# A change to a kernel

A Trainium2 kernel in raw Bass. Each change is traced through the code before it is run; then its result is given, and at the end why.

## The kernel

This version passes the check below.

~~~python
import concourse.bass as bass
from concourse import mybir
from contextlib import ExitStack
FP32 = mybir.dt.float32
FP32R = mybir.dt.float32r
INT32 = mybir.dt.int32
ALU = mybir.AluOpType
ACT = mybir.ActivationFunctionType
P = 128
B = 512
D = 128
F = 27
FP = 32
NCTX = 16
NPAIR = F * (F - 1) // 2
H1, H2 = 512, 256
J1, J2 = H1 // P, H2 // P
NL = F - 1
CH = B // P
NS = 4
NQ = P // NS
GB = 2
GRAM_M = 32 * (NS - 1) + F - 1
GF = 4
N_PICK = 8
PICK_LOW = 4
SPLIT = 15
TABLE_ROWS = 1250
IDS_PARTS = [(0, 1), (1, 3), (3, N_PICK)]
RING = 10
SPLITS = 3
ROW_CHUNKS = 3
ACT_HOT = 2
KT = 3
LOW = range(1, SPLIT)
HIGH = range(SPLIT, F)
LOW_STEPS = (len(LOW) + 3) // 4
HIGH_ROWS = [SPLIT + KT * g + KT - 1 for g in range(4)]
def high_place(n):
    return divmod(n - SPLIT, KT)
def low_place(n):
    return (n - 1) % 4, (n - 1) // 4
def pack_free_rows():
    free = [[32 - HIGH_ROWS[g], 32 * g + HIGH_ROWS[g], t] for g in range(4) for t in range(KT)]
    slots = {}
    for n in reversed(LOW):
        room = min((f for f in free if f[0] >= n), key=lambda f: f[0])
        slots[n] = (room[1], room[2])
        room[0] -= n
        room[1] += n
    ctx, row = [], 0
    for room in sorted(free, key=lambda f: -f[0]):
        k = min(room[0], NCTX - row)
        if k > 0:
            ctx.append((row, k, room[1], room[2]))
            row += k
    return slots, ctx
LOW_AT, CTX_AT = pack_free_rows()
def plan_features(rows):
    order = sorted(range(F), key=lambda f: (rows[f], f))
    picked, gathered = sorted(order[:N_PICK]), sorted(order[N_PICK:])
    n_low = SPLIT - PICK_LOW
    return picked[:PICK_LOW] + gathered[:n_low] + gathered[n_low:] + picked[PICK_LOW:]
PICK_POS = list(range(PICK_LOW)) + list(range(F - N_PICK + PICK_LOW, F))
GATHER_POS = range(PICK_LOW, F - N_PICK + PICK_LOW)
LOW_GROUPS = [range(a, min(a + GF, SPLIT)) for a in range(PICK_LOW, SPLIT, GF)]
GROUPS = LOW_GROUPS + [range(a, min(a + GF, GATHER_POS[-1] + 1)) for a in range(SPLIT, GATHER_POS[-1] + 1, GF)]
QSTEP = 8
QB = QSTEP // GB
MOVED = CH - 2
GRAMS = [(c, q0) for c in range(CH) for q0 in range(0, NQ, QSTEP)]
GRAMS_OF_CHUNK = NQ // QSTEP
def turns(chunk, first=0, end=len(GROUPS)):
    return [("turn", chunk, k) for k in range(first, end)]
def grams(chunk, first=0, end=GRAMS_OF_CHUNK):
    return [("gram", chunk * GRAMS_OF_CHUNK + i) for i in range(first, end)]
def weave(*runs):
    return [step for run in runs for step in run]
def picks(first, end):
    return [("pick", i) for i in range(first, end)]
STEPS = weave(
    picks(0, 4), turns(0, 0, 1), picks(4, 5), turns(0, 1, 3), picks(5, 6), turns(0, 3, 4), picks(6, 7), turns(0, 4),
    picks(7, N_PICK),
    grams(0, 0, 2), turns(1, 0, 1), grams(0, 2, 3), turns(1, 1, 3), grams(0, 3, 4), turns(1, 3),
    grams(1), [("layer1", 0)], turns(2, 0, 2), [("layer2", 0)], turns(2, 2, 3), [("layer3", 0)], turns(2, 3),
    grams(2, 0, 2), [("layer1", 1)], grams(2, 2, 3), [("layer2", 1)], grams(2, 3), [("layer3", 1)], turns(3, 0, 2),
    [("layer1", 2)], turns(3, 2, 3), [("layer2", 2)], turns(3, 3, 4), [("layer3", 2)], turns(3, 4),
    grams(3), [("layer1", 3), ("layer2", 3), ("layer3", 3)])
FILLS = [s for s in STEPS if s[0] in ("pick", "turn")]
def on_act(step):
    return step[0] == "pick" or step[2] % 2 == 1
def evicted(step):
    return sum(1 for s in FILLS[:FILLS.index(step) + 1] if on_act(s) == on_act(step))
def turned_at(step):
    return sum(1 for s in FILLS[:FILLS.index(step) + 1] if s[0] == "turn")
def build(nc, ids, ids_t, tables, feature, ctx_t, w1, w1_low, b1, w2, b2, w3, out):
    with ExitStack() as stack:
        def sbuf(name, shape, dt=FP32):
            return stack.enter_context(nc.sbuf_tensor(name, shape, dt))
        def psum(name, shape):
            return stack.enter_context(nc.psum_tensor(name, shape, FP32))
        def sem(name):
            return stack.enter_context(nc.semaphore(name))
        picked = [tables[feature[pos]] for pos in PICK_POS]
        blocks = [-(-t.shape[0] // P) for t in picked]
        parts = [t.shape[0] // b for t, b in zip(picked, blocks)]
        assert all(p * b == t.shape[0] for p, b, t in zip(parts, blocks, picked))
        first_block = [sum(blocks[:i]) for i in range(N_PICK + 1)]
        max_blocks = max(blocks)
        spread = P - 16
        idx = sbuf("idx", [P, CH, F], INT32)
        ids_all = sbuf("ids_all", [P, N_PICK, B], INT32)
        row_of = {b: sbuf(f"row_of_{b}", [P, b]) for b in sorted(set(blocks))}
        minus_row = {b: sbuf(f"minus_row_{b}", [P, b]) for b in sorted(set(blocks))}
        table = sbuf("table", [P, 2, max_blocks, D])
        table_hi = sbuf("table_hi", [P, SPLITS, max_blocks, D], FP32R)
        table_lo = sbuf("table_lo", [P, SPLITS, max_blocks, D], FP32R)
        hot = sbuf("hot", [P, RING, B], FP32R)
        distance = sbuf("distance", [P, ACT_HOT, B])
        ident = sbuf("ident", [P, P])
        rows = sbuf("rows", [P, ROW_CHUNKS, len(GATHER_POS), D])
        emb = sbuf("emb", [P, CH, NQ, NS, FP])
        z = sbuf("z", [P, KT, B])
        z_low = sbuf("z_low", [P, LOW_STEPS, B])
        w1s = sbuf("w1s", [P, KT, H1])
        w2s = sbuf("w2s", [P, J1, H2])
        w3s = sbuf("w3s", [P, J2])
        b1s = sbuf("b1s", [P, J1])
        b2s = sbuf("b2s", [P, J2])
        h1 = sbuf("h1", [P, 2, J1, P])
        h2 = sbuf("h2", [P, 2, J2, P])
        y = sbuf("y", [1, B])
        turn_bank = [psum(f"turn_bank_{i}", [P, GF, P]) for i in range(2)]
        gram = psum("gram", [P, 2 * GB, 512])
        hidden = [psum(f"hidden_{i}", [P, 4, P]) for i in range(2)]
        low_w1 = table[:, :, :, :].rearrange("p a b d -> p (a b d)")[:, 0:LOW_STEPS * H1]
        ids_in = sem("ids_in")
        ids_all_in = [sem(f"ids_all_in_{part}") for part in range(len(IDS_PARTS))]
        table_in = [sem(f"table_in_{i}") for i in range(2)]
        gathered = [[sem(f"gathered_{c}_{k}") for k in range(len(GROUPS))] for c in range(CH)]
        rows_numbered = sem("rows_numbered")
        rows_negated = sem("rows_negated")
        ident_zeroed = sem("ident_zeroed")
        ident_made = sem("ident_made")
        emb_zeroed = sem("emb_zeroed")
        z_zeroed = sem("z_zeroed")
        hi_written = sem("hi_written")
        lo_written = sem("lo_written")
        hot_dve = sem("hot_dve")
        hot_act = sem("hot_act")
        distance_written = sem("distance_written")
        hot_used = sem("hot_used")
        weights_in = sem("weights_in")
        turned = sem("turned")
        emb_act = sem("emb_act")
        emb_dve = sem("emb_dve")
        gram_done = sem("gram_done")
        z_dve = sem("z_dve")
        z_act = sem("z_act")
        low_moved = [sem(f"low_moved_{c}") for c in range(MOVED)]
        low_w1_in = sem("low_w1_in")
        l1_done = sem("l1_done")
        h1_written = sem("h1_written")
        l2_done = sem("l2_done")
        h2_written = sem("h2_written")
        l3_done = sem("l3_done")
        y_written = sem("y_written")
        out_stored = sem("out_stored")
        n_weight_dmas = 5 + len(CTX_AT)
        block = stack.enter_context(nc.Block())
        def ids_part(i):
            return next(k for k, (a, e) in enumerate(IDS_PARTS) if a <= i < e)
        def act_blocks(i):
            return range(blocks[i] - ACT_HOT, blocks[i])
        def hot_slot(i, k):
            return (first_block[i] + k) % RING
        def evict_turn(engine, copy, step):
            _, c, k = step
            group = GROUPS[k]
            engine.wait_ge(turned, turned_at(step))
            return copy(emb[:, c, :, :, group[0]:group[-1] + 1],
                        turn_bank[FILLS.index(step) % 2][:, 0:len(group), :].rearrange("p f (s q) -> p q s f", s=NS))
        def gram_quadrants(i):
            return range(0, 2)
        def evict_gram(copy, i, quadrants):
            c, q0 = GRAMS[i]
            bank = (i % 2) * GB
            for s in quadrants:
                src = gram[32 * s:32 * s + 32, bank:bank + GB, 0:QB * NS * NL].rearrange(
                    "p k (q s n) -> p k q s n", q=QB, s=NS)[:, :, :, s, :]
                col = c * P + s * NQ + q0
                for g in range(4):
                    steps = len(range(1 + g, SPLIT, 4))
                    dst = z_low[32 * g:32 * g + SPLIT - 1, 0:steps, col:col + QSTEP]
                    copy(dst.rearrange("p t (k q) -> p k q t", k=GB), src[0:SPLIT - 1, :, :, g:g + 4 * steps - 3:4])
                    first = SPLIT + KT * g - 1
                    dst = z[32 * g:32 * g + HIGH_ROWS[g], :, col:col + QSTEP]
                    last = copy(dst.rearrange("p t (k q) -> p k q t", k=GB),
                                src[0:HIGH_ROWS[g], :, :, first:first + KT])
            return last
        @block.sync
        def _(sp):
            def load_table(i):
                if i >= 2:
                    sp.wait_ge(lo_written, i - 1)
                view = picked[i].rearrange("(p b) d -> p b d", b=blocks[i])
                for a, e in ((0, spread), (spread, parts[i])):
                    sp.dma_start(table[a:e, i % 2, 0:blocks[i], :], view[a:e, :, :]).then_inc(table_in[i % 2], 16)
            def load_ids(part):
                a, e = IDS_PARTS[part]
                sp.dma_start(ids_all[:, a:e, :].rearrange("p i b -> p (i b)"),
                             ids_t[0:1, a * B:e * B].to_broadcast([P, (e - a) * B])).then_inc(ids_all_in[part], 16)
            sp.dma_start(idx[:, :, :], ids.rearrange("(c p) f -> p c f", p=P)).then_inc(ids_in, 16)
            load_ids(0)
            load_table(0)
            load_ids(1)
            load_table(1)
            load_ids(2)
            for i in range(2, N_PICK):
                load_table(i)
            sp.dma_start(w1s[:, :, :], w1).then_inc(weights_in, 16)
            sp.dma_start(w2s[:, :, :], w2.rearrange("(t p) n -> p t n", p=P)).then_inc(weights_in, 16)
            sp.dma_start(w3s[:, :], w3).then_inc(weights_in, 16)
            sp.dma_start(b1s[:, :], b1).then_inc(weights_in, 16)
            sp.dma_start(b2s[:, :], b2).then_inc(weights_in, 16)
            sp.wait_ge(z_zeroed, 2)
            for row, k, part, t in CTX_AT:
                sp.dma_start(z[part:part + k, t, :], ctx_t[row:row + k, :]).then_inc(weights_in, 16)
            sp.wait_ge(lo_written, N_PICK)
            sp.dma_start(low_w1, w1_low).then_inc(low_w1_in, 16)
            for c in range(MOVED):
                sp.wait_ge(z_dve, GRAMS_OF_CHUNK * (c + 1))
                sp.wait_ge(z_act, GRAMS_OF_CHUNK * (c + 1))
                cols = slice(c * P, (c + 1) * P)
                for n in LOW:
                    g, t = low_place(n)
                    part, kt = LOW_AT[n]
                    sp.dma_start(z[part:part + n, kt, cols], z_low[32 * g:32 * g + n, t, cols]).then_inc(
                        low_moved[c], 16)
            sp.wait_ge(y_written, CH)
            sp.dma_start(out, y[:, :]).then_inc(out_stored, 16)
            sp.wait_ge(out_stored, 16)
        @block.gpsimd
        def _(pool):
            for b in row_of:
                nc.gpsimd.iota(row_of[b][:, :], pattern=[[1, b]], base=0, channel_multiplier=b,
                               allow_small_or_imprecise_dtypes=True).then_inc(rows_numbered, 1)
            nc.gpsimd.memset(ident[:, :], 0.0).then_inc(ident_zeroed, 1)
            pool.wait_ge(ident_zeroed, 1)
            nc.gpsimd.affine_select(out=ident[:, :], in_=ident[:, :], compare_op=ALU.not_equal, fill=1.0,
                                    base=0, pattern=[[-1, P]], channel_multiplier=1).then_inc(ident_made, 1)
            nc.gpsimd.memset(z[:, :, :], 0.0).then_inc(z_zeroed, 1)
            nc.gpsimd.memset(z_low[:, :, MOVED * P:B], 0.0).then_inc(z_zeroed, 1)
            pool.wait_ge(ids_in, 16)
            for c in range(CH):
                for k, group in enumerate(GROUPS):
                    if c >= ROW_CHUNKS:
                        pool.wait_ge(turned, turned_at(("turn", c - ROW_CHUNKS, k)))
                    for pos in group:
                        f = feature[pos]
                        pool.indirect_dma_start(
                            out=rows[:, c % ROW_CHUNKS, pos - PICK_LOW, :], out_offset=None, in_=tables[f][:, :],
                            in_offset=bass.IndirectOffsetOnAxis(ap=idx[:, c, f:f + 1], axis=0),
                        ).then_inc(gathered[c][k], 16)
        @block.vector
        def _(dve):
            def make_hot(i):
                dve.wait_ge(ids_all_in[ids_part(i)], 16)
                n = parts[i]
                for k in range(blocks[i]):
                    if k in act_blocks(i):
                        continue
                    if first_block[i] + k >= RING:
                        dve.wait_ge(hot_used, first_block[i] + k - RING + 1)
                    nc.vector.tensor_scalar(hot[0:n, hot_slot(i, k), :], ids_all[0:n, i, :],
                                            row_of[blocks[i]][0:n, k:k + 1], None, ALU.is_equal).then_inc(hot_dve, 1)
            def split_low(i):
                n = parts[i]
                dve.wait_ge(hi_written, i + 1)
                if i >= SPLITS:
                    dve.wait_ge(hot_used, first_block[i - SPLITS + 1])
                nc.vector.tensor_tensor(table_lo[0:n, i % SPLITS, 0:blocks[i], :], table[0:n, i % 2, 0:blocks[i], :],
                                        table_hi[0:n, i % SPLITS, 0:blocks[i], :].bitcast(FP32),
                                        ALU.subtract).then_inc(lo_written, 1)
            nc.vector.memset(emb[:, :, :, :, F:FP].rearrange("p c q s f -> p (c q s) f"), 0.0).then_inc(emb_zeroed, 1)
            dve.wait_ge(rows_numbered, len(row_of))
            make_hot(0)
            split_low(0)
            split_low(1)
            for step in STEPS:
                if step[0] == "pick":
                    i = step[1]
                    if i + 1 < N_PICK:
                        make_hot(i + 1)
                    if i + 2 < N_PICK:
                        split_low(i + 2)
                elif step[0] == "turn" and not on_act(step):
                    evict_turn(dve, nc.vector.tensor_copy, step).then_inc(emb_dve, 1)
                elif step[0] == "gram":
                    if step[1] == 0:
                        dve.wait_ge(z_zeroed, 2)
                    dve.wait_ge(gram_done, step[1] + 1)
                    evict_gram(nc.vector.tensor_copy, step[1], gram_quadrants(step[1])).then_inc(z_dve, 1)
        @block.scalar
        def _(act):
            def split_high(i):
                n = parts[i]
                act.wait_ge(table_in[i % 2], 32 * (i // 2 + 1))
                if i >= SPLITS:
                    act.wait_ge(hot_used, first_block[i - SPLITS + 1])
                nc.scalar.copy(table_hi[0:n, i % SPLITS, 0:blocks[i], :], table[0:n, i % 2, 0:blocks[i], :]).then_inc(
                    hi_written, 1)
            def make_hot(i):
                n = parts[i]
                act.wait_ge(ids_all_in[ids_part(i)], 16)
                for d, k in enumerate(act_blocks(i)):
                    if i >= 1:
                        act.wait_ge(hot_act, ACT_HOT * (i - 1) + d + 1)
                    nc.scalar.activation(distance[0:n, d, :], ids_all[0:n, i, :], ACT.Abs,
                                         bias=minus_row[blocks[i]][0:n, k:k + 1]).then_inc(distance_written, 1)
                for d, k in enumerate(act_blocks(i)):
                    if first_block[i] + k >= RING:
                        act.wait_ge(hot_used, first_block[i] + k - RING + 1)
                    act.wait_ge(distance_written, ACT_HOT * i + d + 1)
                    nc.scalar.activation(hot[0:n, hot_slot(i, k), :], distance[0:n, d, :], ACT.Relu,
                                         bias=1.0, scale=-1.0).then_inc(hot_act, 1)
            act.wait_ge(rows_numbered, len(row_of))
            for b in row_of:
                nc.scalar.mul(minus_row[b][:, :], row_of[b][:, :], -1.0).then_inc(rows_negated, 1)
            split_high(0)
            act.wait_ge(rows_negated, len(row_of))
            make_hot(0)
            split_high(1)
            for step in STEPS:
                if step[0] == "pick":
                    i = step[1]
                    fill = FILLS.index(step)
                    if i + 1 < N_PICK:
                        make_hot(i + 1)
                    act.wait_ge(hot_used, first_block[i + 1])
                    nc.scalar.copy(
                        emb[:, :, :, :, PICK_POS[i]],
                        turn_bank[fill % 2][:, :, :].rearrange("p c (s q) -> p c q s", s=NS)).then_inc(emb_act, 1)
                    if i + 2 < N_PICK:
                        split_high(i + 2)
                elif step[0] == "turn" and on_act(step):
                    evict_turn(act, nc.scalar.copy, step).then_inc(emb_act, 1)
                elif step[0] == "gram":
                    if step[1] == 0:
                        act.wait_ge(z_zeroed, 2)
                    act.wait_ge(gram_done, step[1] + 1)
                    evict_gram(nc.scalar.copy, step[1], range(gram_quadrants(step[1])[-1] + 1, NS)).then_inc(z_act, 1)
                elif step[0] == "layer1":
                    c = step[1]
                    if c == 0:
                        act.wait_ge(weights_in, 16 * n_weight_dmas)
                    for j in range(J1):
                        if j % 2 == 0:
                            act.wait_ge(l1_done, 2 * c + j // 2 + 1)
                        last = nc.scalar.activation(h1[:, c % 2, j, :], hidden[j // 2][:, j % 2, :], ACT.Relu,
                                                    bias=b1s[:, j:j + 1])
                    last.then_inc(h1_written, 1)
                elif step[0] == "layer2":
                    c = step[1]
                    for j in range(J2):
                        act.wait_ge(l2_done, 2 * c + j + 1)
                        last = nc.scalar.activation(h2[:, c % 2, j, :], hidden[j][:, 2, :], ACT.Relu,
                                                    bias=b2s[:, j:j + 1])
                    last.then_inc(h2_written, 1)
                elif step[0] == "layer3":
                    c = step[1]
                    act.wait_ge(l3_done, c + 1)
                    nc.scalar.copy(y[:, c * P:(c + 1) * P], hidden[0][0:1, 3, :]).then_inc(y_written, 1)
        @block.tensor
        def _(pe):
            def wait_bank(fill):
                if fill >= 2:
                    before = FILLS[fill - 2]
                    pe.wait_ge(emb_act if on_act(before) else emb_dve, evicted(before))
            pe.wait_ge(ident_made, 1)
            for step in STEPS:
                if step[0] == "pick":
                    i = step[1]
                    fill = FILLS.index(step)
                    wait_bank(fill)
                    pe.wait_ge(lo_written, i + 1)
                    n = parts[i]
                    bank = turn_bank[fill % 2][:, :, :].rearrange("p c s -> p (c s)")
                    dve_blocks = blocks[i] - ACT_HOT
                    for k in range(blocks[i]):
                        if k in act_blocks(i):
                            pe.wait_ge(hot_act, ACT_HOT * i + k - dve_blocks + 1)
                        else:
                            pe.wait_ge(hot_dve, first_block[i] - ACT_HOT * i + k + 1)
                        nc.tensor.matmul(bank, table_hi[0:n, i % SPLITS, k, :], hot[0:n, hot_slot(i, k), :],
                                         start=(k == 0), stop=False)
                        last = nc.tensor.matmul(bank, table_lo[0:n, i % SPLITS, k, :], hot[0:n, hot_slot(i, k), :],
                                                start=False, stop=(k == blocks[i] - 1))
                        last.then_inc(hot_used, 1)
                elif step[0] == "turn":
                    _, c, k = step
                    group = GROUPS[k]
                    fill = FILLS.index(step)
                    wait_bank(fill)
                    pe.wait_ge(gathered[c][k], 16 * len(group))
                    for pos in group:
                        last = nc.tensor.transpose(turn_bank[fill % 2][:, pos - group[0], :],
                                                   rows[:, c % ROW_CHUNKS, pos - PICK_LOW, :], ident[:, :])
                    last.then_inc(turned, 1)
                elif step[0] == "gram":
                    i = step[1]
                    c, q0 = GRAMS[i]
                    if i == 0:
                        pe.wait_ge(emb_zeroed, 1)
                    if i >= 2:
                        pe.wait_ge(z_dve, i - 1)
                        pe.wait_ge(z_act, i - 1)
                    if q0 == 0:
                        own = [s for s in FILLS if s[0] == "pick" or s[1] == c]
                        pe.wait_ge(emb_act, max(evicted(s) for s in own if on_act(s)))
                        pe.wait_ge(emb_dve, max(evicted(s) for s in own if not on_act(s)))
                    for k in range(GB):
                        for qq in range(QB):
                            q = q0 + k * QB + qq
                            last = nc.tensor.matmul(
                                gram[0:GRAM_M, (i % 2) * GB + k, qq * NS * NL:(qq + 1) * NS * NL],
                                emb[:, c, q, :, :].rearrange("p s f -> p (s f)")[:, 0:GRAM_M],
                                emb[:, c, q, :, 1:F], start=True, stop=True)
                    last.then_inc(gram_done, 1)
                elif step[0] == "layer1":
                    c = step[1]
                    cols = slice(c * P, (c + 1) * P)
                    if c == 0:
                        pe.wait_ge(weights_in, 16 * n_weight_dmas)
                    else:
                        pe.wait_ge(y_written, c)
                    pe.wait_ge(z_dve, GRAMS_OF_CHUNK * (c + 1))
                    pe.wait_ge(z_act, GRAMS_OF_CHUNK * (c + 1))
                    terms = [(w1s[:, t, :], z[:, t, cols]) for t in range(KT)]
                    if c < MOVED:
                        pe.wait_ge(low_moved[c], 16 * len(LOW))
                    else:
                        pe.wait_ge(low_w1_in, 16)
                        terms += [(low_w1[:, t * H1:(t + 1) * H1], z_low[:, t, cols]) for t in range(LOW_STEPS)]
                    for j in range(J1):
                        for t, (w, x) in enumerate(terms):
                            last = nc.tensor.matmul(hidden[j // 2][:, j % 2, :], w[:, j * P:(j + 1) * P], x,
                                                    start=(t == 0), stop=(t == len(terms) - 1))
                        if j % 2 == 1:
                            last.then_inc(l1_done, 1)
                elif step[0] == "layer2":
                    c = step[1]
                    pe.wait_ge(h1_written, c + 1)
                    for j in range(J2):
                        for t in range(J1):
                            last = nc.tensor.matmul(hidden[j][:, 2, :], w2s[:, t, j * P:(j + 1) * P],
                                                    h1[:, c % 2, t, :], start=(t == 0), stop=(t == J1 - 1))
                        last.then_inc(l2_done, 1)
                elif step[0] == "layer3":
                    c = step[1]
                    pe.wait_ge(h2_written, c + 1)
                    for t in range(J2):
                        last = nc.tensor.matmul(hidden[0][0:1, 3, :], w3s[:, t:t + 1],
                                                h2[:, c % 2, t, :], start=(t == 0), stop=(t == J2 - 1))
                    last.then_inc(l3_done, 1)
def kernel(**inputs):
    import numpy as _np
    import concourse.bacc as _bacc
    from concourse import mybir as _mybir
    from concourse.bass_utils import run_bass_kernel_spmd as _run
    nc = _bacc.Bacc("TRN2", target_bir_lowering=False, num_devices=1)
    arrays = {}
    def dram(name, a):
        a = _np.ascontiguousarray(a)
        arrays[f"in_{name}_dram"] = a
        return nc.dram_tensor(f"in_{name}_dram", a.shape, _mybir.dt.from_np(a.dtype), kind="ExternalInput").ap()
    ids = dram("ids", inputs["ids"])
    tables = [dram(f"tbl_{f}", inputs[f"tbl_{f}"]) for f in range(F)]
    feature = plan_features([t.shape[0] for t in tables])
    ids_t = dram("ids_t", _np.asarray(inputs["ids"]).T[[feature[pos] for pos in PICK_POS]].reshape(1, N_PICK * B))
    ctx_t = dram("ctx_t", _np.asarray(inputs["dense_ctx"]).T)
    w_top1 = _np.asarray(inputs["W_top1"])
    w1_rows = _np.zeros((P, KT, H1), w_top1.dtype)
    first_pair = [f * (F - 1) - f * (f - 1) // 2 - f - 1 for f in range(F)]
    w1_low_rows = _np.zeros((P, LOW_STEPS, H1), w_top1.dtype)
    for n in range(1, F):
        part, t = LOW_AT[n] if n < SPLIT else (32 * high_place(n)[0], high_place(n)[1])
        for m in range(n):
            a, b = sorted((feature[m], feature[n]))
            w1_rows[part + m, t] = w_top1[first_pair[a] + b]
            if n < SPLIT:
                g, t_low = low_place(n)
                w1_low_rows[32 * g + m, t_low] = w_top1[first_pair[a] + b]
    w1_low = dram("W_top1_low", w1_low_rows.reshape(P, LOW_STEPS * H1))
    for row, k, part, t in CTX_AT:
        w1_rows[part:part + k, t] = w_top1[NPAIR + row:NPAIR + row + k]
    w1 = dram("W_top1", w1_rows)
    b1 = dram("b_top1", _np.asarray(inputs["b_top1"]).reshape(J1, P).T)
    w2 = dram("W_top2", inputs["W_top2"])
    b2 = dram("b_top2", _np.asarray(inputs["b_top2"]).reshape(J2, P).T)
    w3 = dram("W_top3", _np.asarray(inputs["W_top3"]).reshape(J2, P).T)
    out = nc.dram_tensor("out_0_dram", (1, B), FP32, kind="ExternalOutput").ap()
    build(nc, ids, ids_t, tables, feature, ctx_t, w1, w1_low, b1, w2, b2, w3, out)
    r = _run(nc, [arrays], core_ids=[0])
    return _np.asarray(r.results[0]["out_0_dram"]).reshape(B, 1)
~~~

## The check

Each version is built for the chip and then run in the instruction-level simulator with its race detector on. The run must end, and the outputs must be finite and agree with the reference within bounds. A version can fail by a data race, a semaphore race, a deadlock, NaN or inf, wrong values, a read of memory that it has not written, or a refusal by the build. The simulator fills memory that was never written with NaN and refuses most reads of bytes that still belong to an earlier tile.

## Change 1, to the kernel above

~~~diff
--- before.py
+++ after.py
@@ -15,77 +15,71 @@
 NPAIR = F * (F - 1) // 2
 H1, H2 = 512, 256
 J1, J2 = H1 // P, H2 // P
-NL = F - 1
 CH = B // P
 NS = 4
 NQ = P // NS
 GB = 2
-GRAM_M = 32 * (NS - 1) + F - 1
 GF = 4
 N_PICK = 8
-PICK_LOW = 4
-SPLIT = 15
-TABLE_ROWS = 1250
 IDS_PARTS = [(0, 1), (1, 3), (3, N_PICK)]
-RING = 10
+RING = 15
 SPLITS = 3
 ROW_CHUNKS = 3
 ACT_HOT = 2
-KT = 3
-LOW = range(1, SPLIT)
-HIGH = range(SPLIT, F)
-LOW_STEPS = (len(LOW) + 3) // 4
-HIGH_ROWS = [SPLIT + KT * g + KT - 1 for g in range(4)]
-def high_place(n):
-    return divmod(n - SPLIT, KT)
-def low_place(n):
-    return (n - 1) % 4, (n - 1) // 4
-def pack_free_rows():
-    free = [[32 - HIGH_ROWS[g], 32 * g + HIGH_ROWS[g], t] for g in range(4) for t in range(KT)]
-    slots = {}
-    for n in reversed(LOW):
-        room = min((f for f in free if f[0] >= n), key=lambda f: f[0])
-        slots[n] = (room[1], room[2])
-        room[0] -= n
-        room[1] += n
-    ctx, row = [], 0
-    for room in sorted(free, key=lambda f: -f[0]):
-        k = min(room[0], NCTX - row)
-        if k > 0:
-            ctx.append((row, k, room[1], room[2]))
-            row += k
-    return slots, ctx
-LOW_AT, CTX_AT = pack_free_rows()
+KT = 4
+REPEATED = range(3, 6)
+SLOTS = [
+    (9, range(0, 8, 2), range(19, 23)),
+    (10, range(7, 11), range(23, 27)),
+    (19, range(12, 20, 2), range(0, 4)),
+    (16, range(11, 19, 2), range(6, 10))]
+ROWS = [F + len(REPEATED)] * 3 + [F]
+FR = ROWS[0]
+M_GRAM = 32 * (NS - 1) + FR
+def position(row):
+    return row if row < F else REPEATED[row - F]
+def pair_places():
+    places = {}
+    for g, (split, left, right) in enumerate(SLOTS):
+        for t in range(KT):
+            for row in range(ROWS[g]):
+                m, n = position(row), (left if row < split else right)[t]
+                if m != n:
+                    places.setdefault((min(m, n), max(m, n)), (32 * g + row, t))
+    assert len(places) == NPAIR
+    return places
+PAIR_AT = pair_places()
+CTX_ROWS = 32 - ROWS[3]
+CTX_AT = [(row, min(CTX_ROWS, NCTX - row), 96 + ROWS[3], row // CTX_ROWS) for row in range(0, NCTX, CTX_ROWS)]
 def plan_features(rows):
     order = sorted(range(F), key=lambda f: (rows[f], f))
-    picked, gathered = sorted(order[:N_PICK]), sorted(order[N_PICK:])
-    n_low = SPLIT - PICK_LOW
-    return picked[:PICK_LOW] + gathered[:n_low] + gathered[n_low:] + picked[PICK_LOW:]
-PICK_POS = list(range(PICK_LOW)) + list(range(F - N_PICK + PICK_LOW, F))
-GATHER_POS = range(PICK_LOW, F - N_PICK + PICK_LOW)
-LOW_GROUPS = [range(a, min(a + GF, SPLIT)) for a in range(PICK_LOW, SPLIT, GF)]
-GROUPS = LOW_GROUPS + [range(a, min(a + GF, GATHER_POS[-1] + 1)) for a in range(SPLIT, GATHER_POS[-1] + 1, GF)]
-QSTEP = 8
-QB = QSTEP // GB
-MOVED = CH - 2
-GRAMS = [(c, q0) for c in range(CH) for q0 in range(0, NQ, QSTEP)]
-GRAMS_OF_CHUNK = NQ // QSTEP
+    return sorted(order[:N_PICK]) + sorted(order[N_PICK:])
+GATHER_POS = range(N_PICK, F)
+GROUPS = [range(a, min(a + GF, F)) for a in range(N_PICK, F, GF)]
+GRAMS_OF_CHUNK = 4
+STEP_Q = NQ // GRAMS_OF_CHUNK
+BANK_Q = STEP_Q // GB
+BANK_COLS = BANK_Q * NS * F
+assert BANK_COLS <= 512
 def turns(chunk, first=0, end=len(GROUPS)):
     return [("turn", chunk, k) for k in range(first, end)]
 def grams(chunk, first=0, end=GRAMS_OF_CHUNK):
     return [("gram", chunk * GRAMS_OF_CHUNK + i) for i in range(first, end)]
+def layer(n, chunk):
+    return [(f"layer{n}", chunk)]
 def weave(*runs):
     return [step for run in runs for step in run]
 def picks(first, end):
     return [("pick", i) for i in range(first, end)]
 STEPS = weave(
-    picks(0, 4), turns(0, 0, 1), picks(4, 5), turns(0, 1, 3), picks(5, 6), turns(0, 3, 4), picks(6, 7), turns(0, 4),
-    picks(7, N_PICK),
+    picks(0, 4), turns(0, 0, 1), picks(4, 5), turns(0, 1, 2), picks(5, 6), turns(0, 2, 3), picks(6, 7), turns(0, 3, 4),
+    picks(7, N_PICK), turns(0, 4),
     grams(0, 0, 2), turns(1, 0, 1), grams(0, 2, 3), turns(1, 1, 3), grams(0, 3, 4), turns(1, 3),
-    grams(1), [("layer1", 0)], turns(2, 0, 2), [("layer2", 0)], turns(2, 2, 3), [("layer3", 0)], turns(2, 3),
-    grams(2, 0, 2), [("layer1", 1)], grams(2, 2, 3), [("layer2", 1)], grams(2, 3), [("layer3", 1)], turns(3, 0, 2),
-    [("layer1", 2)], turns(3, 2, 3), [("layer2", 2)], turns(3, 3, 4), [("layer3", 2)], turns(3, 4),
-    grams(3), [("layer1", 3), ("layer2", 3), ("layer3", 3)])
+    grams(1, 0, 2), turns(2, 0, 1), grams(1, 2, 3), layer(1, 0), turns(2, 1, 2), grams(1, 3), layer(2, 0), turns(2, 2, 3),
+    layer(3, 0), layer(1, 1), turns(2, 3, 4), layer(2, 1), turns(2, 4), layer(3, 1),
+    grams(2, 0, 2), turns(3, 0, 1), grams(2, 2, 3), turns(3, 1, 2), grams(2, 3), turns(3, 2, 3),
+    layer(1, 2), turns(3, 3, 4), layer(2, 2), layer(3, 2), turns(3, 4),
+    grams(3), layer(1, 3), layer(2, 3), layer(3, 3))
 FILLS = [s for s in STEPS if s[0] in ("pick", "turn")]
 def on_act(step):
     return step[0] == "pick" or step[2] % 2 == 1
@@ -93,7 +87,7 @@
     return sum(1 for s in FILLS[:FILLS.index(step) + 1] if on_act(s) == on_act(step))
 def turned_at(step):
     return sum(1 for s in FILLS[:FILLS.index(step) + 1] if s[0] == "turn")
-def build(nc, ids, ids_t, tables, feature, ctx_t, w1, w1_low, b1, w2, b2, w3, out):
+def build(nc, ids, ids_t, tables, feature, ctx_t, w1, b1, w2, b2, w3, out):
     with ExitStack() as stack:
         def sbuf(name, shape, dt=FP32):
             return stack.enter_context(nc.sbuf_tensor(name, shape, dt))
@@ -101,7 +95,7 @@
             return stack.enter_context(nc.psum_tensor(name, shape, FP32))
         def sem(name):
             return stack.enter_context(nc.semaphore(name))
-        picked = [tables[feature[pos]] for pos in PICK_POS]
+        picked = [tables[feature[pos]] for pos in range(N_PICK)]
         blocks = [-(-t.shape[0] // P) for t in picked]
         parts = [t.shape[0] // b for t, b in zip(picked, blocks)]
         assert all(p * b == t.shape[0] for p, b, t in zip(parts, blocks, picked))
@@ -121,7 +115,6 @@
         rows = sbuf("rows", [P, ROW_CHUNKS, len(GATHER_POS), D])
         emb = sbuf("emb", [P, CH, NQ, NS, FP])
         z = sbuf("z", [P, KT, B])
-        z_low = sbuf("z_low", [P, LOW_STEPS, B])
         w1s = sbuf("w1s", [P, KT, H1])
         w2s = sbuf("w2s", [P, J1, H2])
         w3s = sbuf("w3s", [P, J2])
@@ -133,7 +126,6 @@
         turn_bank = [psum(f"turn_bank_{i}", [P, GF, P]) for i in range(2)]
         gram = psum("gram", [P, 2 * GB, 512])
         hidden = [psum(f"hidden_{i}", [P, 4, P]) for i in range(2)]
-        low_w1 = table[:, :, :, :].rearrange("p a b d -> p (a b d)")[:, 0:LOW_STEPS * H1]
         ids_in = sem("ids_in")
         ids_all_in = [sem(f"ids_all_in_{part}") for part in range(len(IDS_PARTS))]
         table_in = [sem(f"table_in_{i}") for i in range(2)]
@@ -143,7 +135,9 @@
         ident_zeroed = sem("ident_zeroed")
         ident_made = sem("ident_made")
         emb_zeroed = sem("emb_zeroed")
+        repeated = sem("repeated")
         z_zeroed = sem("z_zeroed")
+        z_based = [sem(f"z_based_{e}") for e in ("dve", "act")]
         hi_written = sem("hi_written")
         lo_written = sem("lo_written")
         hot_dve = sem("hot_dve")
@@ -157,8 +151,6 @@
         gram_done = sem("gram_done")
         z_dve = sem("z_dve")
         z_act = sem("z_act")
-        low_moved = [sem(f"low_moved_{c}") for c in range(MOVED)]
-        low_w1_in = sem("low_w1_in")
         l1_done = sem("l1_done")
         h1_written = sem("h1_written")
         l2_done = sem("l2_done")
@@ -180,23 +172,22 @@
             engine.wait_ge(turned, turned_at(step))
             return copy(emb[:, c, :, :, group[0]:group[-1] + 1],
                         turn_bank[FILLS.index(step) % 2][:, 0:len(group), :].rearrange("p f (s q) -> p q s f", s=NS))
-        def gram_quadrants(i):
-            return range(0, 2)
-        def evict_gram(copy, i, quadrants):
-            c, q0 = GRAMS[i]
-            bank = (i % 2) * GB
+        def evict_gram(engine, copy, based, i, quadrants):
+            c, part = divmod(i, GRAMS_OF_CHUNK)
+            bank, col = (i % 2) * GB, c * P + part * STEP_Q
+            def move(s, g, rows, columns):
+                src = gram[32 * s:32 * s + rows, bank:bank + GB, 0:BANK_COLS].rearrange(
+                    "p k (q s n) -> p k q s n", q=BANK_Q, s=NS)[:, :, :, s, columns[0]:columns[-1] + 1:columns.step]
+                dst = z[32 * g:32 * g + rows, :, col + s * NQ:col + s * NQ + STEP_Q]
+                return copy(dst.rearrange("p t (k q) -> p k q t", k=GB), src)
             for s in quadrants:
-                src = gram[32 * s:32 * s + 32, bank:bank + GB, 0:QB * NS * NL].rearrange(
-                    "p k (q s n) -> p k q s n", q=QB, s=NS)[:, :, :, s, :]
-                col = c * P + s * NQ + q0
-                for g in range(4):
-                    steps = len(range(1 + g, SPLIT, 4))
-                    dst = z_low[32 * g:32 * g + SPLIT - 1, 0:steps, col:col + QSTEP]
-                    copy(dst.rearrange("p t (k q) -> p k q t", k=GB), src[0:SPLIT - 1, :, :, g:g + 4 * steps - 3:4])
-                    first = SPLIT + KT * g - 1
-                    dst = z[32 * g:32 * g + HIGH_ROWS[g], :, col:col + QSTEP]
-                    last = copy(dst.rearrange("p t (k q) -> p k q t", k=GB),
-                                src[0:HIGH_ROWS[g], :, :, first:first + KT])
+                for g, (_, _, right) in enumerate(SLOTS):
+                    last = move(s, g, ROWS[g], right)
+            last.then_inc(based, 1)
+            engine.wait_ge(based, i + 1)
+            for s in quadrants:
+                for g, (split, left, _) in enumerate(SLOTS):
+                    last = move(s, g, split, left)
             return last
         @block.sync
         def _(sp):
@@ -223,20 +214,9 @@
             sp.dma_start(w3s[:, :], w3).then_inc(weights_in, 16)
             sp.dma_start(b1s[:, :], b1).then_inc(weights_in, 16)
             sp.dma_start(b2s[:, :], b2).then_inc(weights_in, 16)
-            sp.wait_ge(z_zeroed, 2)
+            sp.wait_ge(z_zeroed, 1)
             for row, k, part, t in CTX_AT:
                 sp.dma_start(z[part:part + k, t, :], ctx_t[row:row + k, :]).then_inc(weights_in, 16)
-            sp.wait_ge(lo_written, N_PICK)
-            sp.dma_start(low_w1, w1_low).then_inc(low_w1_in, 16)
-            for c in range(MOVED):
-                sp.wait_ge(z_dve, GRAMS_OF_CHUNK * (c + 1))
-                sp.wait_ge(z_act, GRAMS_OF_CHUNK * (c + 1))
-                cols = slice(c * P, (c + 1) * P)
-                for n in LOW:
-                    g, t = low_place(n)
-                    part, kt = LOW_AT[n]
-                    sp.dma_start(z[part:part + n, kt, cols], z_low[32 * g:32 * g + n, t, cols]).then_inc(
-                        low_moved[c], 16)
             sp.wait_ge(y_written, CH)
             sp.dma_start(out, y[:, :]).then_inc(out_stored, 16)
             sp.wait_ge(out_stored, 16)
@@ -250,7 +230,6 @@
             nc.gpsimd.affine_select(out=ident[:, :], in_=ident[:, :], compare_op=ALU.not_equal, fill=1.0,
                                     base=0, pattern=[[-1, P]], channel_multiplier=1).then_inc(ident_made, 1)
             nc.gpsimd.memset(z[:, :, :], 0.0).then_inc(z_zeroed, 1)
-            nc.gpsimd.memset(z_low[:, :, MOVED * P:B], 0.0).then_inc(z_zeroed, 1)
             pool.wait_ge(ids_in, 16)
             for c in range(CH):
                 for k, group in enumerate(GROUPS):
@@ -259,7 +238,7 @@
                     for pos in group:
                         f = feature[pos]
                         pool.indirect_dma_start(
-                            out=rows[:, c % ROW_CHUNKS, pos - PICK_LOW, :], out_offset=None, in_=tables[f][:, :],
+                            out=rows[:, c % ROW_CHUNKS, pos - N_PICK, :], out_offset=None, in_=tables[f][:, :],
                             in_offset=bass.IndirectOffsetOnAxis(ap=idx[:, c, f:f + 1], axis=0),
                         ).then_inc(gathered[c][k], 16)
         @block.vector
@@ -282,7 +261,12 @@
                 nc.vector.tensor_tensor(table_lo[0:n, i % SPLITS, 0:blocks[i], :], table[0:n, i % 2, 0:blocks[i], :],
                                         table_hi[0:n, i % SPLITS, 0:blocks[i], :].bitcast(FP32),
                                         ALU.subtract).then_inc(lo_written, 1)
-            nc.vector.memset(emb[:, :, :, :, F:FP].rearrange("p c q s f -> p (c q s) f"), 0.0).then_inc(emb_zeroed, 1)
+            def repeat(c):
+                if c == 0:
+                    dve.wait_ge(emb_act, evicted(("pick", REPEATED[-1])))
+                nc.vector.tensor_copy(emb[:, c, :, :, F:FR],
+                                      emb[:, c, :, :, REPEATED[0]:REPEATED[-1] + 1]).then_inc(repeated, 1)
+            nc.vector.memset(emb[:, :, :, :, FR:FP].rearrange("p c q s f -> p (c q s) f"), 0.0).then_inc(emb_zeroed, 1)
             dve.wait_ge(rows_numbered, len(row_of))
             make_hot(0)
             split_low(0)
@@ -294,13 +278,18 @@
                         make_hot(i + 1)
                     if i + 2 < N_PICK:
                         split_low(i + 2)
+                    if i == N_PICK - 1:
+                        repeat(0)
                 elif step[0] == "turn" and not on_act(step):
                     evict_turn(dve, nc.vector.tensor_copy, step).then_inc(emb_dve, 1)
                 elif step[0] == "gram":
                     if step[1] == 0:
-                        dve.wait_ge(z_zeroed, 2)
+                        dve.wait_ge(z_zeroed, 1)
                     dve.wait_ge(gram_done, step[1] + 1)
-                    evict_gram(nc.vector.tensor_copy, step[1], gram_quadrants(step[1])).then_inc(z_dve, 1)
+                    evict_gram(dve, nc.vector.tensor_copy, z_based[0], step[1], (0, 1)).then_inc(z_dve, 1)
+                    c, part = divmod(step[1], GRAMS_OF_CHUNK)
+                    if part == 0 and c + 1 < CH:
+                        repeat(c + 1)
         @block.scalar
         def _(act):
             def split_high(i):
@@ -339,7 +328,7 @@
                         make_hot(i + 1)
                     act.wait_ge(hot_used, first_block[i + 1])
                     nc.scalar.copy(
-                        emb[:, :, :, :, PICK_POS[i]],
+                        emb[:, :, :, :, i],
                         turn_bank[fill % 2][:, :, :].rearrange("p c (s q) -> p c q s", s=NS)).then_inc(emb_act, 1)
                     if i + 2 < N_PICK:
                         split_high(i + 2)
@@ -347,9 +336,9 @@
                     evict_turn(act, nc.scalar.copy, step).then_inc(emb_act, 1)
                 elif step[0] == "gram":
                     if step[1] == 0:
-                        act.wait_ge(z_zeroed, 2)
+                        act.wait_ge(z_zeroed, 1)
                     act.wait_ge(gram_done, step[1] + 1)
-                    evict_gram(nc.scalar.copy, step[1], range(gram_quadrants(step[1])[-1] + 1, NS)).then_inc(z_act, 1)
+                    evict_gram(act, nc.scalar.copy, z_based[1], step[1], (2, 3)).then_inc(z_act, 1)
                 elif step[0] == "layer1":
                     c = step[1]
                     if c == 0:
@@ -383,7 +372,7 @@
                     i = step[1]
                     fill = FILLS.index(step)
                     wait_bank(fill)
-                    pe.wait_ge(lo_written, i + 1)
+                    pe.wait_ge(hi_written, i + 1)
                     n = parts[i]
                     bank = turn_bank[fill % 2][:, :, :].rearrange("p c s -> p (c s)")
                     dve_blocks = blocks[i] - ACT_HOT
@@ -394,6 +383,8 @@
                             pe.wait_ge(hot_dve, first_block[i] - ACT_HOT * i + k + 1)
                         nc.tensor.matmul(bank, table_hi[0:n, i % SPLITS, k, :], hot[0:n, hot_slot(i, k), :],
                                          start=(k == 0), stop=False)
+                    pe.wait_ge(lo_written, i + 1)
+                    for k in range(blocks[i]):
                         last = nc.tensor.matmul(bank, table_lo[0:n, i % SPLITS, k, :], hot[0:n, hot_slot(i, k), :],
                                                 start=False, stop=(k == blocks[i] - 1))
                         last.then_inc(hot_used, 1)
@@ -405,27 +396,28 @@
                     pe.wait_ge(gathered[c][k], 16 * len(group))
                     for pos in group:
                         last = nc.tensor.transpose(turn_bank[fill % 2][:, pos - group[0], :],
-                                                   rows[:, c % ROW_CHUNKS, pos - PICK_LOW, :], ident[:, :])
+                                                   rows[:, c % ROW_CHUNKS, pos - N_PICK, :], ident[:, :])
                     last.then_inc(turned, 1)
                 elif step[0] == "gram":
                     i = step[1]
-                    c, q0 = GRAMS[i]
+                    c, part = divmod(i, GRAMS_OF_CHUNK)
                     if i == 0:
                         pe.wait_ge(emb_zeroed, 1)
                     if i >= 2:
                         pe.wait_ge(z_dve, i - 1)
                         pe.wait_ge(z_act, i - 1)
-                    if q0 == 0:
+                    if part == 0:
+                        pe.wait_ge(repeated, c + 1)
                         own = [s for s in FILLS if s[0] == "pick" or s[1] == c]
                         pe.wait_ge(emb_act, max(evicted(s) for s in own if on_act(s)))
                         pe.wait_ge(emb_dve, max(evicted(s) for s in own if not on_act(s)))
                     for k in range(GB):
-                        for qq in range(QB):
-                            q = q0 + k * QB + qq
+                        for qq in range(BANK_Q):
+                            q = part * STEP_Q + k * BANK_Q + qq
                             last = nc.tensor.matmul(
-                                gram[0:GRAM_M, (i % 2) * GB + k, qq * NS * NL:(qq + 1) * NS * NL],
-                                emb[:, c, q, :, :].rearrange("p s f -> p (s f)")[:, 0:GRAM_M],
-                                emb[:, c, q, :, 1:F], start=True, stop=True)
+                                gram[0:M_GRAM, (i % 2) * GB + k, qq * NS * F:(qq + 1) * NS * F],
+                                emb[:, c, q, :, :].rearrange("p s f -> p (s f)")[:, 0:M_GRAM],
+                                emb[:, c, q, :, 0:F], start=True, stop=True)
                     last.then_inc(gram_done, 1)
                 elif step[0] == "layer1":
                     c = step[1]
@@ -436,16 +428,10 @@
                         pe.wait_ge(y_written, c)
                     pe.wait_ge(z_dve, GRAMS_OF_CHUNK * (c + 1))
                     pe.wait_ge(z_act, GRAMS_OF_CHUNK * (c + 1))
-                    terms = [(w1s[:, t, :], z[:, t, cols]) for t in range(KT)]
-                    if c < MOVED:
-                        pe.wait_ge(low_moved[c], 16 * len(LOW))
-                    else:
-                        pe.wait_ge(low_w1_in, 16)
-                        terms += [(low_w1[:, t * H1:(t + 1) * H1], z_low[:, t, cols]) for t in range(LOW_STEPS)]
                     for j in range(J1):
-                        for t, (w, x) in enumerate(terms):
-                            last = nc.tensor.matmul(hidden[j // 2][:, j % 2, :], w[:, j * P:(j + 1) * P], x,
-                                                    start=(t == 0), stop=(t == len(terms) - 1))
+                        for t in range(KT):
+                            last = nc.tensor.matmul(hidden[j // 2][:, j % 2, :], w1s[:, t, j * P:(j + 1) * P],
+                                                    z[:, t, cols], start=(t == 0), stop=(t == KT - 1))
                         if j % 2 == 1:
                             last.then_inc(l1_done, 1)
                 elif step[0] == "layer2":
@@ -477,21 +463,14 @@
     ids = dram("ids", inputs["ids"])
     tables = [dram(f"tbl_{f}", inputs[f"tbl_{f}"]) for f in range(F)]
     feature = plan_features([t.shape[0] for t in tables])
-    ids_t = dram("ids_t", _np.asarray(inputs["ids"]).T[[feature[pos] for pos in PICK_POS]].reshape(1, N_PICK * B))
+    ids_t = dram("ids_t", _np.asarray(inputs["ids"]).T[[feature[pos] for pos in range(N_PICK)]].reshape(1, N_PICK * B))
     ctx_t = dram("ctx_t", _np.asarray(inputs["dense_ctx"]).T)
     w_top1 = _np.asarray(inputs["W_top1"])
     w1_rows = _np.zeros((P, KT, H1), w_top1.dtype)
     first_pair = [f * (F - 1) - f * (f - 1) // 2 - f - 1 for f in range(F)]
-    w1_low_rows = _np.zeros((P, LOW_STEPS, H1), w_top1.dtype)
-    for n in range(1, F):
-        part, t = LOW_AT[n] if n < SPLIT else (32 * high_place(n)[0], high_place(n)[1])
-        for m in range(n):
-            a, b = sorted((feature[m], feature[n]))
-            w1_rows[part + m, t] = w_top1[first_pair[a] + b]
-            if n < SPLIT:
-                g, t_low = low_place(n)
-                w1_low_rows[32 * g + m, t_low] = w_top1[first_pair[a] + b]
-    w1_low = dram("W_top1_low", w1_low_rows.reshape(P, LOW_STEPS * H1))
+    for (m, n), (part, t) in PAIR_AT.items():
+        a, b = sorted((feature[m], feature[n]))
+        w1_rows[part, t] = w_top1[first_pair[a] + b]
     for row, k, part, t in CTX_AT:
         w1_rows[part:part + k, t] = w_top1[NPAIR + row:NPAIR + row + k]
     w1 = dram("W_top1", w1_rows)
@@ -500,6 +479,6 @@
     b2 = dram("b_top2", _np.asarray(inputs["b_top2"]).reshape(J2, P).T)
     w3 = dram("W_top3", _np.asarray(inputs["W_top3"]).reshape(J2, P).T)
     out = nc.dram_tensor("out_0_dram", (1, B), FP32, kind="ExternalOutput").ap()
-    build(nc, ids, ids_t, tables, feature, ctx_t, w1, w1_low, b1, w2, b2, w3, out)
+    build(nc, ids, ids_t, tables, feature, ctx_t, w1, b1, w2, b2, w3, out)
     r = _run(nc, [arrays], core_ids=[0])
     return _np.asarray(r.results[0]["out_0_dram"]).reshape(B, 1)
~~~

### Trace

1. The hunks in order:
 - Constants: `RING` 10→15, `KT` 3→4. `SLOTS`, `ROWS`, `FR`, `M_GRAM`, `PAIR_AT` and a new `CTX_AT` replace the low/high split. `TABLE_ROWS` goes.
 - Features: picks become positions 0..7 and gathers 8..26. `GROUPS` is rebuilt and `STEPS` is rewoven.
 - Buffers: `z_low` and `low_w1` go; `hot`, `z` and `w1s` grow.
 - Semaphores: `repeated` and `z_based` arrive; `low_moved` and `low_w1_in` go.
 - `evict_gram`: right columns, a wait, then left columns over them.
 - SP: the low moves go, and `z_zeroed` counts to 1.
 - Vector: `repeat(c)` copies positions 3..5 into slots 27..29.
 - Tensor: all hi matmuls of a pick, then all lo; gram moving width is 108; layer 1 has 4 terms.
 - Host: weights are placed by `PAIR_AT`.

2. Does `assert len(places) == NPAIR` hold with 351 pairs? Columns 11..18 sit at rows 0..15 (odd) or 0..18 (even), so they meet every lower position. Among themselves, the odd pair (15,17) uses row 15. Columns 19..22 have rows 9..26 plus 3..5, and 23..26 have rows 10..26 plus 3..5. Position 9 with 23 comes from group 3, right column 9, row 23. Positions 0..3 with 19..26 come from group 2, and 6..9 with 19..26 from group 3. Pair (1,3) is group 2 column 1 at row 27; (1,2) is group 0 column 2 at row 1. Pair (9,10) is group 1 column 10 at row 9. Every pair is found, and `m != n` drops the diagonals. `setdefault` gives one weighted place; duplicates keep zero weight over finite values.

3. Context: `CTX_ROWS` is 5. The four entries put 5, 5, 5 and 1 rows at partition 123, t = 0..3. Evictions of group 3 stop at partition 122, so there is no overlap. `n_weight_dmas` is 9 and SP issues 5 + 4.

4. Gram shapes: `M_GRAM` is 96+30 = 126. `BANK_Q` is 4 and `BANK_COLS` is 4*4*27 = 432, inside one 512-column bank. Reads reach partition 96+30 = 126, exactly what is written. `columns[0]:columns[-1]+1:columns.step` for `range(0, 8, 2)` is 0:7:2, four columns against KT = 4. Each matmul has `start=True` and accumulates with no other, so clearing a bank's bits harms nothing.

5. Is the double write of `z` ordered? Right moves write up to 30 rows, and left moves overwrite rows below `split`. `last.then_inc(based, 1)` and `engine.wait_ge(based, i + 1)` stand between them on the same engine. The Trainium skill's ScalarE/VectorE section in PSUM states these queues are strict FIFO, so the last move's completion covers earlier ones. Each engine has its own `based`, reaching 1 at gram 0, 8 at gram 7 and 16 at gram 15. DVE has PSUM quadrants 0,1 and ACT 2,3, with disjoint `z` columns. PE refills a bank pair after `z_dve` and `z_act` reach i-1. This closes.

6. Who writes emb slots 27..31? 30..31 come from the memset on `emb_zeroed`; 27..29 from `repeat(c)`. `repeat(0)` waits for `evicted(("pick", 5))`, and each pick copy covers all four chunks. Later repeats follow on the same DVE. PE waits `repeated` to c+1 at part 0, and `repeat(c + 1)` is issued after the first gram of chunk c. Chunk 3's is therefore the fourth increment, at gram 8. No missing writer remains.

7. Could the new pick order lock? PE for pick i holds all its hot slots until the lo loop. With ten blocks, one pick takes 10 of 15. ACT's `make_hot(i + 1)` can wait on part of pick i. Besides `wait_bank`, PE needs only `hi_written` and `lo_written` of i (written at step i-2) and hot of i (step i-1), so it progresses. Table reuse waits `hot_used` of `first_block[i - 2]`, after both passes of pick i-3. `start` only at k = 0 of hi and `stop` at the last lo keep one group in one bank. No cycle.

8. `STEPS`: five groups per chunk, each listed once; grams 0..15 and layers 0..3 appear in order. Fills: picks 0..3 are 0..3, turn(0,0) is 4, pick 5 is 7, turn(0,4) is 12. `wait_bank` looks two back, already evicted in program order. Layer 1 of chunk c waits `y_written` c, so `hidden` is free; `z_dve` and `z_act` wait at 4(c+1). The removed low moves take their waits with them.

9. Remaining writers: `z` is zeroed once, and SP, DVE and ACT wait `z_zeroed` 1. `rows` index `pos - N_PICK` is 0..18 in 19 slots. PSUM stays at 2+4+2 banks.

10. SBUF space. Does growth fit? `hot` +10240, `z` +2048, `w1s` +2048, `z_low` -8192: net +6144 bytes. Apart from `table`, `table_hi`, `table_lo` and the small row tiles: idx 432, ids_all 16384, hot 30720, distance 4096, ident 512, rows 29184, emb 65536, z 8192, w1s 8192, w2s 4096, w3s/b1s/b2s 32, h1 4096, h2 2048, y 2048. That is 175568 bytes.

11. Per block, `table` takes 1024 bytes, and `table_hi` and `table_lo` 1536 each: 4096. The row tiles add about 8. Ten blocks give about 216608 bytes. The Trainium skill's SBUF page gives about 208 KiB usable, 212992 bytes, after the DMA scratch. Ten blocks overshoot by about 3.6 KB; nine give about 212504 and fit; eight fit easily.

12. Which is it? The tables' shapes are left out. The old `low_w1` slice of 2048 elements needs at least eight blocks. The old `TABLE_ROWS = 1250` is unread, but 1250 = 10 * 125 satisfies the exact-division assert, and the old `RING = 10` matches ten blocks. At ten blocks the old total is about 210464, under the limit with little left, which agrees with the old aliasing of `low_w1` onto `table`. At eight blocks about 10 KB stood free, making that alias needless. The signs favour ten without proving it.

13. Weighing: ordering, coverage and counts all close. The riskiest access in logic is the left-over-right write of `z`, closed by `engine.wait_ge(based, i + 1)`. The one open matter is space. If the largest picked table has 1250 rows, allocation of the SBUF tensors should be refused while building, before anything runs; if it has nine blocks or fewer, the version should pass. The forecast leans slightly to the refusal.

Verdict before the run: the build refuses it (chance of passing: 45 in 100).

### Result

The version passed the check.

## Why change 1 passed

A near version deadlocked:

~~~text
DeadlockException: Deadlock detected!
simulate(): machine quiescent with 29 timeline(s) still parked — deadlock:
  core 0 I-1061: parked on SemWait { wait: SyncWait { sync_type: semaphore, id: 148, ant_name: Some("l1_done"), wait_mode: sem_ge_imm, wait_value: Some(3), wait_reg: None }, receive_overhead_ns: 8 }
  core 0 I-1654: parked on SemWait { wait: SyncWait { sync_type: semaphore, id: 153, ant_name: Some("y_written"), wait_mode: sem_ge_imm, wait_value: Some(1), wait_reg: None }, receive_overhead_ns: 12 }
[cut]
~~~

From that version to this one:

~~~diff
--- before.py
+++ after.py
@@ -77,5 +77,5 @@
     grams(0, 0, 2), turns(1, 0, 1), grams(0, 2, 3), turns(1, 1, 3), grams(0, 3, 4), turns(1, 3),
     grams(1, 0, 2), turns(2, 0, 1), grams(1, 2, 3), layer(1, 0), turns(2, 1, 2), grams(1, 3), layer(2, 0), turns(2, 2, 3),
-    layer(1, 1), layer(3, 0), turns(2, 3, 4), layer(2, 1), turns(2, 4), layer(3, 1),
+    layer(3, 0), layer(1, 1), turns(2, 3, 4), layer(2, 1), turns(2, 4), layer(3, 1),
     grams(2, 0, 2), turns(3, 0, 1), grams(2, 2, 3), turns(3, 1, 2), grams(2, 3), turns(3, 2, 3),
     layer(1, 2), turns(3, 3, 4), layer(2, 2), layer(3, 2), turns(3, 4),
~~~

The fragile place is the order of layers in `STEPS`, which drives both PE and ACT. Before the first layer of each chunk c after chunk 0 PE runs `pe.wait_ge(y_written, c)`. Only ACT's "layer3" branch raises `y_written`, after `act.wait_ge(l3_done, c + 1)`, and PE raises `l3_done` in its own "layer3". So layer 3 of chunk c-1 must precede layer 1 of chunk c. This version writes `layer(3, 0), layer(1, 1)`; `layer(3, 1)` also precedes `layer(1, 2)`, and `layer(3, 2)` precedes `layer(1, 3)`.

The near version wrote `layer(1, 1), layer(3, 0)`. PE stops at `y_written` 1 with layer 3 of chunk 0 behind it. ACT, in layer 1 of chunk 1, stops at `l1_done` 2*1 + 0 + 1 = 3; chunk 0 gave two. ACT's copy that would raise `y_written` is behind that wait. The message prints these two waits, value 3 and value 1; it names no engines, but in the code only ACT waits on `l1_done`, and the wait for `y_written` 1 is PE's, since SP waits for `CH`, which is 4. The rule comes from the code: a wait on another engine must not precede, on its own stream, the work that its increment depends on. The starting kernel was protected by `("layer3", 0)` standing before `("layer1", 1)`.

On a chip. No chip run of this version is shown, and a pass in the simulator leaves that open.

The trace in hindsight. Steps 11 to 13 lowered the forecast on the allocation. The sums of steps 10 and 11 recount correctly (175568, 216608), but ten blocks rested on `TABLE_ROWS = 1250`, which no line reads, on the old `RING = 10` and on the old `low_w1` alias, of which step 12 itself says "The signs favour ten without proving it". The table shapes are left out, and the skill's "≈208 KiB" was used as an exact builder limit. The pass shows that this allocation was accepted; it does not show whether there are fewer than ten blocks or a larger limit. The near version, with the same buffers, also reached simulation.

Step 8 visited the deciding place but only said that layers "appear in order" and that "Layer 1 of chunk c waits `y_written` c, so `hidden` is free". It never followed that wait to its producer. Printing `STEPS` beside `act.wait_ge(l3_done, c + 1)` would have shown that layer 3 of chunk c-1 must stand earlier on PE. Steps 3 to 7 and 9 hold on recount. Step 2's conclusion holds too, but one reason in it is false: column 17 at rows 0..15 does not meet position 16, and the pair (16,17) is found only in column 16 at row 17.

To carry over. When a shared step list is rewoven, trace each cross-engine wait back to its increment and confirm that the work behind the increment stands earlier in every stream that feeds it. A space forecast that depends on unprinted shapes should not outweigh checks the printed code can close.
